# A change to a kernel

A Trainium2 kernel in raw Bass. Each change is traced through the code before it is run; then its result is given, and at the end why.

## The inputs

From the reference program:

~~~python
kernel_name = 'mk_vit_tower_d2_tok_img768_r4_accd10'
~~~

The reference program's inputs, by name, type and shape:

~~~text
x: float32 [4, 3, 224, 224]
L0_tok_conv_w: float32 [192, 3, 4, 4]
L0_tok_conv_b: float32 [192]
L0_tok_k_w: float32 [96, 192]
L0_tok_k_b: float32 [96]
L0_tok_v_w: float32 [96, 192]
L0_tok_v_b: float32 [96]
L0_tok_q_w: float32 [96, 192]
L0_tok_q_b: float32 [96]
L0_tok_proj_w: float32 [192, 96]
L0_tok_proj_b: float32 [192]
L0_attn_Wq: float32 [192, 64]
L0_attn_Wk: float32 [192, 64]
L0_attn_Wv: float32 [192, 192]
L0_attn_Wf: float32 [192, 64]
L0_attn_bf: float32 [64]
L0_attn_Wo: float32 [192, 192]
L0_attn_gamma: float32 [192]
L0_attn_beta: float32 [192]
L0_ffn_w1: float32 [192, 96]
L0_ffn_b1: float32 [96]
L0_ffn_w2: float32 [96, 8]
L0_ffn_b2: float32 [8]
L0_ffn_down_w: float32 [8, 192, 256]
L0_ffn_down_b: float32 [8, 256]
L0_ffn_up_w: float32 [8, 256, 192]
L0_ffn_gamma: float32 [192]
L0_ffn_beta: float32 [192]
L1_attn_w_qkv: float32 [576, 192]
L1_attn_w_proj: float32 [192, 192]
L1_attn_b_proj: float32 [192]
L1_ffn_w_in: float32 [1024, 192]
L1_ffn_g_in: float32 [192]
L1_ffn_w_out: float32 [192, 512]
L1_ffn_g_out: float32 [512]
~~~

## The kernel

This version passes the check below. Parts that the changes do not touch are left out, as marked.

~~~python
from contextlib import ExitStack
import concourse.bass as bass
from concourse import mybir
F32 = mybir.dt.float32
F32R = mybir.dt.float32r
BF16 = mybir.dt.bfloat16
U32 = mybir.dt.uint32
I32 = mybir.dt.int32
ACT = mybir.ActivationFunctionType
ALU = mybir.AluOpType
AX = mybir.AxisListType
B = 4
TOK = 3136
D = 192
KC = 96
T = 112
TPI = TOK // T
NT = B * TPI
CH = 448
TPC = CH // T
# ... lines 21 to 35 left out
Y_SLOT = 7
REST_UNIT = 18
# ... lines 38 to 43 stand in the diff
def allocator(nc, ctx, held=None):
    def sb(name, shape, dt=F32):
        return ctx.enter_context(nc.sbuf_tensor(name, shape, dt))
    def ps(name, shape, dt=F32):
        return ctx.enter_context(nc.psum_tensor(name, shape, dt))
    def sem(name):
        s = ctx.enter_context(nc.semaphore(name))
        if held is not None:
            held.append(s)
        return s
    return sb, ps, sem
def mixer_phase(nc, ins, h, bns, eye, held):
    with ExitStack() as ctx:
        sb, ps, sem = allocator(nc, ctx, held)
# ... lines 58 to 87 left out
        w_in = sem("w_in")
# ... lines 89 to 99 left out
        y_out = sem("y_out")
# ... lines 101 to 111 left out
        dvec = sem("dvec")
        proj_rden = sem("proj_rden")
        stat_out = sem("stat_out")
# ... lines 115 to 146 left out
        def _(pool):
# ... lines 148 to 153 left out
            def split(b):
# ... lines 155 to 197 left out
        def _(pe):
# ... lines 199 to 232 left out
            def shift(g):
# ... lines 234 to 436 left out
def finish_stats(nc, name, bns, mean, rstd, vtok, eps, held=(), own=None):
    with ExitStack() as ctx:
        sb, ps, sem = allocator(nc, ctx, own)
# ... lines 440 to 457 left out
        def _(dve):
            nc.vector.tensor_tensor(mean[:], bns[:, :, 1], bns[:, :, 4], ALU.add).then_inc(done, 1)
            nc.vector.tensor_tensor(dif[:], bns[:, :, 1], bns[:, :, 4], ALU.subtract).then_inc(done, 1)
            nc.vector.tensor_tensor(var[:], bns[:, :, 2], bns[:, :, 5], ALU.add).then_inc(done, 1)
            dve.wait_ge(done, 3)
            nc.vector.tensor_scalar(mean[:], mean[:], 0.5, None, ALU.mult).then_inc(done, 1)
# ... lines 464 to 471 left out
            def link(ins):
                count[0] = count[0] + 1
                ins.then_inc(done, 1)
                dve.wait_ge(done, count[0])
# ... lines 476 to 482 stand in the diff
    VS = D + 2
    G3 = 3
    with ExitStack() as ctx:
        sb, ps, sem = allocator(nc, ctx, held)
# ... lines 487 to 490 left out
        wo = sb("wo", [KC, 2, D])
        betb = sb("betb", [KC, 2, T])
        brow = sb("brow2", [T, D])
        gam = sb("gam", [KC, 2])
# ... lines 495 to 516 left out
        bn = sb("bn2", [T, TPC, 6])
# ... lines 518 to 520 left out
        nT = sb("nT2", [KC, 2, CH])
        w1 = sb("w1_3", [KC, 2, KC])
        b1 = sb("b1_3", [KC, 1])
        w2 = sb("w2_3", [KC + 1, E])
        earlier = sb("before3", [T, T], F32R)
        all_rows = sb("ones3", [T, T], F32R)
        number = sb("number3", [T, E])
# ... lines 528 to 537 stand in the diff
        ex = sb("ex", [T, TPC, E])
        peak = sb("peak3", [T, TPC, 1])
        total = sb("total3", [T, TPC, 1])
        both = sb("both3", [T, TPC, 1])
        top = sb("top3", [T, TPC, E])
# ... lines 543 to 549 left out
        idx = [sb(f"idx3_{i}", [T, TPC * 2], U32) for i in range(G3)]
# ... lines 551 to 566 left out
        prt = pat[0:KC, 0:CH]
        plg = pat[:, CH:CH + TPC * E]
        prk = pat[:, 0:(TPC + 1) * E]
        names = ("w_in", "w_ready", "brow_mm", "minus_out", "xn_ready", "xtr_mm", "xn_half", "xH_out", "xL_out", "wx_in", "wx_high", "wx_low", "qk_mm", "ff_mm", "v_mm",
                 "v_out", "bias_out", "ntr_mm", "nT_out", "wo_mm", "h_out", "gate_in", "gate_out", "elu_in", "elu_out",
                 "cum_out", "dec_out", "qk_out", "ktr_mm", "ktok_out", "at_mm", "at_out", "st_mm", "snap_out",
                 "num_mm", "hhc", "hh_out", "agg_out", "rst_out", "h_half", "dvec", "poolc")
# ... lines 574 to 580 stand in the diff
        NR = 7
        def here(g):
            return 0 <= g < NC
        @block.sync
        def _(sp):
            sp.dma_start(wx[:], ins["wx"]).then_inc(S["wx_in"], 16)
            for dst, name in ((bff, "bff"), (gam, "gam2"),
                              (bet, "bet2"), (sgn, "sgn"), (mask, "mask")):
                sp.dma_start(dst[:], ins[name]).then_inc(S["w_in"], 16)
            sp.dma_start(wo[:], ins["wo2"]).then_inc(S["w_in"], 16)
            for dst, name in ((w1[:], "w1"), (b1[:], "b1"), (w2[:], "w2"), (before[:], "before"),
                              (number[:], "number"), (region[:], "region"), (steps[:], "steps")):
                sp.dma_start(dst, ins[name]).then_inc(R["w_in"], 16)
            for half in range(2):
                sp.dma_start(down[:, :, 2 + half, :].bitcast(F32), ins["down"][:, half]).then_inc(down_in[half], 16)
            sp.wait_ge(R["w_ready"], 2)
            for n in range(E - 1):
                r0 = E * REGION + n * CH
                sp.dma_start(rows_in[r0:r0 + CH].rearrange("(p q) d -> p (q d)", p=T), zero[:]).then_inc(
                    R["filled"], 16)
            sp.wait_ge(R["map_out"], 1)
            for e in range(E):
                r0 = sp.value_load(fill[0:1, e:e + 1], min_val=0, max_val=ROWS - CH)
                sp.dma_start(rows_in[bass.ds(r0, CH)].rearrange("(p q) d -> p (q d)", p=T), zero[:]).then_inc(
                    R["filled"], 16)
            sp.wait_ge(R["filled"], 16 * (2 * E - 1))
        @block.gpsimd
        def _(pool):
            for n, (buf, value) in enumerate(((ones[:], 1.0), (eps5[:], 1e-5), (mhalf[:], -0.5),
                                              (vt[:, :, D:V1], 1.0), (qt[M:128], 0.0), (kt[M:128], 0.0),
                                              (ktok[:, :, M:128], 0.0))):
                nc.gpsimd.memset(buf, value).then_inc(S["w_ready"], 1)
                pool.wait_ge(S["w_ready"], n + 1)
            for n, (buf, value) in enumerate(((r1[KC:KC + 1], 1.0), (zero[:], 0.0))):
                nc.gpsimd.memset(buf, value).then_inc(R["w_ready"], 1)
                pool.wait_ge(R["w_ready"], n + 1)
            def factor(g):
                if g:
                    pool.wait_ge(S["rst_out"], g)
                pool.wait_ge(S["agg_out"], g + 1)
# ... lines 621 to 623 left out
            def factor_route(r):
                if r:
                    pool.wait_ge(R["rstd_out"], r)
                pool.wait_ge(R["agg_out"], r + 1)
                nc.gpsimd.tensor_tensor(veps3[:], agg3[:, :, 1], eps5[:], ALU.add).then_inc(R["veps_out"], 1)
# ... lines 629 to 649 stand in the diff
                    pool.wait_ge(R["high"], 2)
                    nc.gpsimd.memset(down[64:128, :, 3, :].bitcast(F32), 0.0).then_inc(R["cleared"], 1)
                    pool.wait_ge(R["cleared"], 1)
            pool.wait_ge(R["split"], 2)
            for i in range(G3):
                pool.wait_ge(scattered[i], 16 * 2 * TPC * len(range(i, NC, G3)))
        @block.tensor
        def _(pe):
            pe.wait_ge(S["w_in"], 16 * 6)
            pe.wait_ge(S["w_ready"], 8)
# ... lines 660 to 662 left out
            pe.wait_ge(S["w_ready"], 9)
# ... lines 664 to 666 left out
            pe.wait_ge(S["w_ready"], 10)
            def transpose_x(g):
# ... lines 669 to 675 left out
                mm.then_inc(S["xtr_mm"], 1)
            def project(g):
                pe.wait_ge(S["xL_out"], g + 1)
# ... lines 679 to 686 left out
            def values(g):
# ... lines 688 to 690 left out
                for q in range(TPC):
                    ts = slice(q * T, (q + 1) * T)
# ... lines 693 to 822 left out
        def _(act):
            nc.scalar.preload_act_table_set("natural_log_exp_and_others")
            act.wait_ge(S["minus_out"], 1)
            def normalise(g, tiles):
                if 0 in tiles and g >= 2:
                    act.wait_ge(S["xtr_mm"], g - 1)
                for q in tiles:
                    t = g * TPC + q
                    ac = nc.scalar.activation(xn[g % 2][:, q, 0:D], h[:, t, :], ACT.Identity, bias=minus[:, t:t + 1],
# ... lines 832 to 836 left out
            def normalise_route(r, tiles):
# ... lines 838 to 842 left out
                for q in tiles:
                    t = r * TPC + q
                    ac = nc.scalar.activation(x[:, q, 0:D], h[:, t, :], ACT.Identity, bias=minus[:, t:t + 1],
# ... lines 846 to 864 left out
            def gate(g):
# ... lines 866 to 891 left out
            def high(half):
# ... lines 893 to 946 left out
        def _(dve):
# ... lines 948 to 951 left out
            for c in range(2):
                ts = nc.vector.tensor_scalar(betb[:, c, :], ones[0:KC, 0:T], bet[:, c:c + 1], None, ALU.mult)
# ... lines 954 to 956 left out
            for c in range(2):
                ts = nc.vector.tensor_scalar(wo[:, c, :], wo[:, c, :], gam[:, c:c + 1], None, ALU.mult)
            ts.then_inc(S["w_ready"], 1)
            dve.wait_ge(S["brow_mm"], 2)
            for c in range(2):
                ts = nc.vector.scalar_tensor_tensor(wo[:, c, :], pqk[0:KC, 0:D], -1.0 / D, wo[:, c, :],
# ... lines 963 to 969 left out
            def sums_out(g):
                dve.wait_ge(S["num_mm"], g + 1)
                two = [pvo[:, i, 0:2 * VS].rearrange("p (q v) -> p q v", q=2) for i in range(2)]
                for i in range(2):
                    ts = nc.vector.tensor_scalar(den[:, 2 * i:2 * i + 2, :], two[i][:, :, D:V1], 1e-6, None, ALU.add)
# ... lines 975 to 978 left out
                for q in range(TPC):
                    ts = nc.vector.tensor_scalar(hh[:, q, :], two[q // 2][:, q % 2, 0:D], den[:, q, :], None, ALU.mult)
                ts.then_inc(S["hh_out"], 1)
            def sums_stats(g, tiles):
                dve.wait_ge(S["hh_out"], g + 1)
                for q in tiles:
                    bs = nc.vector.bn_stats(bn[:, q, :], hh[:, q, :])
# ... lines 986 to 992 left out
            def gate_in(g):
                dve.wait_ge(S["ff_mm"], g + 1)
                nc.vector.tensor_scalar(gates[:], pff[:, 0:CH], bff[:], ZMIN, ALU.add, ALU.max).then_inc(S["gate_in"], 1)
# ... lines 996 to 1003 left out
                nc.vector.tensor_copy(tail[:], cum[:, CH - 1:CH]).then_inc(S["dvec"], 1)
# ... lines 1005 to 1008 left out
                nc.vector.scalar_tensor_tensor(elu[:], pqk[:, 0:CH], 0.0, elu[:], ALU.max, ALU.add).then_inc(S["dvec"], 1)
# ... lines 1010 to 1031 left out
            def take_stats(g):
                dve.wait_ge(S["bias_out"], g + 1)
                for q in range(TPC):
                    bs = nc.vector.bn_stats(bns[:, g * TPC + q, :], h[:, g * TPC + q, :])
                bs.then_inc(R["stat_out"], 1)
                dve.wait_ge(R["stat_out"], g + 1)
                for q in range(TPC):
                    ag = nc.vector.bn_aggr(agg3[:, q, :], bns[:, g * TPC + q, :])
                ag.then_inc(R["agg_out"], 1)
            def offset(r):
                dve.wait_ge(R["rstd_out"], r + 1)
                ts = slice(r * TPC, (r + 1) * TPC)
# ... lines 1044 to 1046 left out
            def link(ins):
                links[0] = links[0] + 1
                ins.then_inc(R["dvec"], 1)
                dve.wait_ge(R["dvec"], links[0])
# ... lines 1051 to 1057 left out
            def largest(r):
                dve.wait_ge(R["ex_out"], r + 1)
                nc.vector.tensor_reduce(total[:, :, 0], ex[:], AX.X, ALU.add)
                for q in range(TPC):
                    mx = nc.vector.max(top[:, q, :], ex[:, q, :])
                link(mx)
                nc.vector.tensor_tensor(both[:], top[:, :, 0:1], top[:, :, 1:2], ALU.add)
            def choose(r):
                for q in range(TPC):
                    mx = nc.vector.max_index(which[:, q, :], top[:, q, :], ex[:, q, :])
                link(mx)
                link(nc.vector.tensor_tensor(pick[:], number[:].unsqueeze(1).unsqueeze(1).broadcast_to([T, TPC, 2, E]),
                                             which[:, :, 0:2].unsqueeze(3).broadcast_to([T, TPC, 2, E]), ALU.is_equal))
                nc.vector.tensor_tensor(sel[:], pick[:, :, 0, :], pick[:, :, 1, :], ALU.add).then_inc(R["sel_out"], 1)
# ... lines 1072 to 1079 stand in the diff
                                        run[:].unsqueeze(1).broadcast_to([T, TPC, E]), ALU.add).then_inc(R["pos_out"], 1)
                dve.wait_ge(R["pos_out"], r + 1)
                nc.vector.tensor_tensor(run[:], prk[:, TPC * E:(TPC + 1) * E], run[:], ALU.add).then_inc(R["rank_out"], 1)
            def places(r):
                link(nc.vector.tensor_tensor(spot[:], pick[:], pos[:].unsqueeze(2).broadcast_to([T, TPC, 2, E]), ALU.mult))
                link(nc.vector.tensor_reduce(row[:], spot[:].rearrange("p q k e -> p (q k) e"), AX.X, ALU.add))
                nc.vector.tensor_copy(idx[r % G3][:], row[:]).then_inc(R["idx_out"], 1)
                link(nc.vector.tensor_copy(slot[:, r * 2 * TPC:(r + 1) * 2 * TPC], row[:]))
            def split_low(half):
                rows = slice(0, 64 if half == 1 else 128)
                dve.wait_ge(R["high"], half + 1)
                lo = down[rows, :, 2 + half, :]
                nc.vector.tensor_tensor(lo, lo.bitcast(F32), down[rows, :, half, :].bitcast(F32),
                                        ALU.subtract).then_inc(R["split"], 1)
            def map_tiles():
                nc.vector.tensor_copy(fill[:], run[0:1]).then_inc(R["map_out"], 1)
# ... lines 1096 to 1107 left out
                nc.vector.tensor_scalar(tile_e[:], which_e[:], float(E - 1), None, ALU.min).then_inc(R["map_out"], 1)
                link(nc.vector.tensor_tensor(gone_t[:], steps[0:1], gone_t[:], ALU.subtract))
                link(nc.vector.tensor_scalar(which_e[:], which_e[:], float(REGION), None, ALU.mult))
                nc.vector.scalar_tensor_tensor(tile_r[:], gone_t[:], float(CH), which_e[:], ALU.mult,
                                               ALU.add).then_inc(R["map_out"], 1)
# ... lines 1113 to 1125 left out
            dve.wait_ge(R["w_in"], 16 * NR)
# ... lines 1127 to 1129 left out
            for g in range(NC + 3):
# ... lines 1131 to 1147 left out
                    sums_out(g)
                if here(g - 1):
# ... lines 1150 to 1155 stand in the diff
                    gate_in(g + 1)
                    elu_in(g + 1)
# ... lines 1158 to 1166 left out
                if here(g + 1):
                    q_and_k(g + 1)
# ... lines 1169 to 1182 stand in the diff
        with ExitStack() as inner:
            sbi, _, _ = allocator(nc, inner)
            tile_e = sbi("tile_e", [1, 64], I32)
# ... lines 1186 to 1203 stand in the diff
        z = [sb(f"z3_{m}", [128, CH]) for m in range(2)]
        zh = [[sb(f"zh{i}{m}", [128, CH], F32R) for m in range(2)] for i in range(2)]
        zl = [[sb(f"zl{i}{m}", [128, CH], F32R) for m in range(2)] for i in range(2)]
        yb = [sb(f"yb3_{i}", [T, TPC, D]) for i in range(2)]
        moved = sb("moved3", [T, NT * 2])
        jump = [sb(f"jump3_{i}", [T, NT * 2]) for i in range(2)]
# ... lines 1210 to 1216 stand in the diff
        wd_in = [sem(f"wd_in{i}_3b") for i in range(2)]
        up_in = [sem(f"up_in{i}_3b") for i in range(2)]
        block = ctx.enter_context(nc.Block())
        def tiles(eng, tile):
# ... lines 1221 to 1225 left out
            for t in (NTILE - 2, NTILE - 1):
                tile(t, t % 2, t // 2, last=(t == NTILE - 1), enter=False)
        def after(t, n):
            return not isinstance(t, int) or t >= n
        @block.sync
        def _(sp):
            sp.dma_start(downb[:], ins["downb"]).then_inc(S["w_in"], 16)
            def rows(ap, t):
                r0 = sp.value_load(tile_r[0:1, bass.ds(t, 1)], min_val=0, max_val=ROWS - CH)
                return ap[bass.ds(r0, CH)].rearrange("(p q) d -> p (q d)", p=T)
            def load(t, i):
                src = rows(rows_in, t)
# ... lines 1238 to 1243 stand in the diff
                src = down[:].bitcast(F32)[:, bass.ds(e, 1)].rearrange("p e w d -> p (e w d)")
                if after(t, 2):
                    sp.wait_ge(S["w_in"], 16)
                    sp.wait_ge(S["down_mm"], 2 * t - 2)
                sp.dma_start(wd[i][:].bitcast(F32).rearrange("p w d -> p (w d)"), src).then_inc(wd_in[i], 16)
            def tile(t, i, n, last=False, enter=True):
# ... lines 1250 to 1265 left out
        def _(pe):
            def expert(t):
                return pe.value_load(tile_e[0:1, bass.ds(t, 1)], min_val=0, max_val=E - 1)
            def front(t, i, n):
                pe.wait_ge(x_in[i], 16 * (n + 1))
                if not isinstance(t, int) or t > 0:
                    pe.wait_ge(S["xL_out"], t)
# ... lines 1273 to 1275 left out
                mm.then_inc(S["xtr_mm"], 1)
            def down_product(t, i, n):
                pe.wait_ge(wd_in[i], 16 * (n + 1))
                pe.wait_ge(S["xL_out"], t + 1)
                for m in range(2):
                    if not isinstance(t, int) or t > 0:
                        pe.wait_ge(S["z_out"], 2 * t - 1 + m)
# ... lines 1283 to 1314 left out
        def _(act):
# ... lines 1316 to 1322 left out
            def gelu(t, i):
                e = act.value_load(tile_e[0:1, bass.ds(t, 1)], min_val=0, max_val=E - 1)
                for m in range(2):
                    bias = downb[:, bass.ds(2 * e + m, 1)]
# ... lines 1327 to 1329 left out
                    act.wait_ge(S["down_mm"], 2 * t + m + 1)
                    nc.scalar.activation(z[m][:], pz[m][:, 0:CH], ACT.Gelu, bias=bias)
                    nc.scalar.activation(zh[i][m][:], pz[m][:, 0:CH], ACT.Gelu, bias=bias).then_inc(S["z_out"], 1)
            def store(t, i):
                act.wait_ge(S["w_in"], 16)
                act.wait_ge(S["y_out"], 2 * t + 2)
                act.dma_start(rows_out[bass.ds(t * CH, CH)].rearrange("(p q) d -> p (q d)", p=T),
                              yb[i][:].rearrange("p q d -> p (q d)")).then_inc(y_store[i], 16)
# ... lines 1338 to 1343 left out
            def high(half):
                act.wait_ge(up_in[half], 16)
                nc.scalar.copy(uph[:, half * E:(half + 1) * E, :],
                               upl[:, half * E:(half + 1) * E, :].bitcast(F32)).then_inc(S["high"], 1)
# ... lines 1348 to 1354 left out
        def _(pool):
            def tile(t, i, n, last=False, enter=True):
                for m in range(2):
                    if m or not isinstance(t, int) or t > 0:
                        pool.wait_ge(S["zl_out"], 2 * t + m)
                    pool.wait_ge(S["z_out"], 2 * t + m + 1)
                    nc.gpsimd.tensor_tensor(zl[i][m][:], z[m][:], zh[i][m][:].bitcast(F32),
                                            ALU.subtract).then_inc(S["zl_out"], 1)
            tiles(pool, tile)
        @block.vector
        def _(dve):
            def take_low(t, i):
                dve.wait_ge(S["xT_out"], t + 1)
# ... lines 1368 to 1380 stand in the diff
                    step[0] = step[0] + 1
                    ins.then_inc(S["dvec"], 1)
                    dve.wait_ge(S["dvec"], step[0])
                link(nc.vector.tensor_scalar(moved[:], slot[:], float(REGION), shift[:, 1:2], ALU.is_ge, ALU.mult))
                for e in range(2, E):
                    nc.vector.tensor_scalar(jump[e % 2][:], slot[:], float(e * REGION), shift[:, e:e + 1], ALU.is_ge,
                                            ALU.mult).then_inc(S["dvec"], 1)
                    step[0] = step[0] + 1
                    dve.wait_ge(S["dvec"], step[0])
                    link(nc.vector.tensor_tensor(moved[:], moved[:], jump[e % 2][:], ALU.add))
                nc.vector.tensor_tensor(place[:], slot[:], moved[:], ALU.add)
            def tile(t, i, n, last=False, enter=True):
                if not last:
# ... lines 1394 to 1399 stand in the diff
                dve.wait_ge(S["high"], half + 1)
                lo = upl[:, half * E:(half + 1) * E, :]
# ... lines 1402 to 1412 stand in the diff
    COLS = (slice(0, 128), slice(128, D))
    ROWS4 = (128, RB)
    with ExitStack() as ctx:
        sb, ps, sem = allocator(nc, ctx)
        gam = sb("gam3", [T, D])
# ... lines 1418 to 1425 stand in the diff
        veps = sb("veps3", [T, TPC])
        rst = sb("rst3", [T, TPC])
        off = sb("off3", [T, TPC])
# ... lines 1429 to 1452 left out
        kvT = [sb(f"kvT4_{i}", [r, r]) for i, r in enumerate(ROWS4)]
        m1 = sb("m1_4", [128, 2, D])
        wimg = sb("wimg4", [128, 2, D])
        ptr = ps("ptr4", [128, 2, 512])
# ... lines 1457 to 1463 stand in the diff
                 "wi_mm", "wi_out", "o_mm", "h_out", "dvec", "split")
        S = {n: sem(f"{n}_4") for n in names}
# ... lines 1466 to 1472 stand in the diff
        def _(sp):
            sp.dma_start(gam[:], ins["gam3"]).then_inc(S["e_in"], 16)
            sp.dma_start(bet[:], ins["bet3"]).then_inc(S["e_in"], 16)
            for dst, name in ((wT[:], "wT4"), (wq[:], "wq4"), (wpT[:], "wpT4"), (heads[:], "heads"),
                              (wimg[RB:RB + 1, 1, :], "bproj4")):
                sp.dma_start(dst, ins[name]).then_inc(S["w_in"], 16)
        @block.gpsimd
        def _(pool):
            for n, (buf, value) in enumerate(((eps5[:], 1e-5), (mhalf[:], -0.5), (xTB[RB:RB + 1], 1.0),
# ... lines 1482 to 1496 stand in the diff
                pool.wait_ge(S["veps_out"], g + 1)
# ... lines 1498 to 1500 left out
            def factor4(g):
# ... lines 1502 to 1505 left out
                    pool.wait_ge(S["xn_ready"], g)
# ... lines 1507 to 1517 stand in the diff
        def _(pe):
            pe.wait_ge(S["w_in"], 16 * NW)
            pe.wait_ge(S["w_ready"], 4)
            def transposes(g):
                pe.wait_ge(S["xn_ready"], g + 1)
                if g:
                    pe.wait_ge(S["xT_out"], g)
                    pe.wait_ge(S["xL_out"], g)
                for q in range(TPC):
                    for i in range(2):
                        mm = pe.transpose(ptr[:, i, q * T:(q + 1) * T], xn[g % 2][:, q, i * 128:(i + 1) * 128],
                                          eye[0:T, 0:T])
                mm.then_inc(S["xtr_mm"], 1)
# ... lines 1531 to 1539 left out
            def q_and_k(g, b, c):
                for m in range(3):
                    if m == 0:
                        pe.wait_ge(S["xL_out"], g + 1)
# ... lines 1544 to 1557 left out
            def map_out(n):
                if n % CPI == 0:
                    pe.wait_ge(S["wi_out"], n // CPI + 1)
                for r in range(2):
                    pe.wait_ge(S["h_out"], 2 * n + r + 1)
                    for i in range(2):
                        ts = slice((2 * r + i) * T, (2 * r + i + 1) * T)
# ... lines 1565 to 1607 left out
            for s in range(NC):
# ... lines 1609 to 1623 left out
                if s == 0:
                    pe.wait_ge(S["split"], 4)
                q_and_k(s, b, c)
            turn_gram(B - 1)
            map_out(NC - LATE)
            keys_map(B - 1)
            map_out(NC - LATE + 1)
# ... lines 1631 to 1633 left out
            for n in range(NC - LATE + 2, NC):
                map_out(n)
        @block.scalar
        def _(act):
            nc.scalar.preload_act_table(ACT.Abs)
# ... lines 1639 to 1645 stand in the diff
                act.wait_ge(S["off_out"], g + 1)
# ... lines 1647 to 1653 stand in the diff
                act.wait_ge(S["off4_out"], g + 1)
                if g >= 2:
                    act.wait_ge(S["g_mm"], g - 1)
                for cols, src in ((slice(0, D), slice(0, D)), (slice(D, 256), slice(128, D))):
                    for q in range(TPC):
                        t = g * TPC + q
                        ac = nc.scalar.activation(xn[g % 2][:, q, cols], h[:, t, src], ACT.Identity,
                                                  bias=off4[:, q:q + 1], scale=rst4[:, q:q + 1])
                ac.then_inc(S["xn_ready"], 1)
            def high(g):
                act.wait_ge(S["xtr_mm"], g + 1)
                nc.scalar.copy(xh[:, :, :], ptr[:, :, 0:CH]).then_inc(S["xH_out"], 1)
            def copies(g):
                if g >= RING:
                    act.wait_ge(S["o_mm"], 2 * (g - RING) + 2)
                act.wait_ge(S["xL_out"], g + 1)
                nc.scalar.copy(xTA[:, g % RING, :], ptr[:, 0, 0:CH])
                nc.scalar.copy(xTB[0:RB, g % RING, :], ptr[0:RB, 1, 0:CH]).then_inc(S["xT_out"], 1)
# ... lines 1672 to 1677 left out
            for s in range(-LEAD, NC):
                b, c = divmod(s, CPI)
                if s >= 0:
                    high(s)
                if here(s + 2):
                    rows_normed(s + 2)
                if here(s + 1):
                    normalise(s + 1)
# ... lines 1686 to 1693 stand in the diff
                        act.wait_ge(S["g_mm"], CPI * (b + 1))
                        if b:
                            act.wait_ge(S["t2_mm"], b)
                        nc.scalar.copy(gsb[:, 0, :], pg[0][:, 0:D])
# ... lines 1698 to 1718 stand in the diff
                    ag = nc.vector.bn_aggr(agg[:, q, :], bn[:, q, :])
                ag.then_inc(S["agg_out"], 1)
            def offset(g):
                dve.wait_ge(S["rst_out"], g + 1)
                nc.vector.scalar_tensor_tensor(off[:], agg[:, :, 0], -1.0, rst[:], ALU.mult,
                                               ALU.mult).then_inc(S["off_out"], 1)
            def add_moe(g):
                hs = h[:, g * TPC:(g + 1) * TPC, :]
                dve.wait_ge(S["nrm_out"], g + 1)
                nc.vector.tensor_tensor(yf[:], yf[:], gam[:].unsqueeze(1).broadcast_to([T, TPC, D]),
# ... lines 1729 to 1732 left out
                nc.vector.tensor_tensor(hs, hs, yf[:], ALU.add).then_inc(S["hm_out"], 1)
                dve.wait_ge(S["hm_out"], g + 1)
                for q in range(TPC):
                    bs = nc.vector.bn_stats(bn4[:, q, :], h[:, g * TPC + q, :])
                bs.then_inc(S["stat4_out"], 1)
# ... lines 1738 to 1745 left out
            def low(g):
                dve.wait_ge(S["xH_out"], g + 1)
                nc.vector.tensor_tensor(xl[:], ptr[:, 0, 0:CH], xh[:, 0, :].bitcast(F32), ALU.subtract)
                nc.vector.tensor_tensor(xh[64:128, 1, :], ptr[64:128, 1, 0:CH], xh[64:128, 1, :].bitcast(F32),
                                        ALU.subtract).then_inc(S["xL_out"], 1)
# ... lines 1751 to 1767 left out
            def link(ins):
                links[0] = links[0] + 1
                ins.then_inc(S["dvec"], 1)
                dve.wait_ge(S["dvec"], links[0])
# ... lines 1772 to 1792 left out
            def map_projected(b):
                dve.wait_ge(S["m1_mm"], b + 1)
                for i, r in enumerate(ROWS4):
                    ts = nc.vector.tensor_scalar(m1[0:r, i, :], two(i, D), scale[0:r, i:i + 1], None, ALU.mult)
                ts.then_inc(S["m1_out"], 1)
# ... lines 1798 to 1802 left out
            def split_weights():
                for dst, src in ((slice(0, D), slice(0, D)), (slice(D, 256), slice(D + 128, 2 * D)),
                                 (slice(256, 2 * D), slice(D, D + 128))):
                    nc.vector.tensor_copy(wh[:, :, dst], wT[:, :, src]).then_inc(S["split"], 1)
                dve.wait_ge(S["split"], 3)
# ... lines 1808 to 1812 left out
                tt.then_inc(S["split"], 1)
            dve.sem_inc(S["h_out"], 2)
            dve.wait_ge(S["w_in"], 16 * NW)
            split_weights()
            dve.wait_ge(S["e_in"], 32)
            for s in range(-3, NC):
# ... lines 1819 to 1825 left out
                if s >= CPI and c == 0:
                    gram_turned(b - 1)
# ... lines 1828 to 1834 stand in the diff
                    map_projected(b - 1)
                if here(s + 2):
# ... lines 1837 to 1856 left out
def bit_ffn_phase(nc, ins, h, bns, mean, rstd, var, eye, out):
    HID = 512
    MAGIC = 12582912.0
    with ExitStack() as ctx:
        sb, ps, sem = allocator(nc, ctx)
# ... lines 1862 to 1877 left out
        xr = sb("xr5", [T, TPC, D])
# ... lines 1879 to 1886 left out
        yg = sb("yg5", [T, TPC, HID])
# ... lines 1888 to 1905 left out
        S = {n: sem(f"{n}_5") for n in names}
# ... lines 1907 to 2004 left out
        def _(act):
# ... lines 2006 to 2024 left out
            def scaled_y(g):
                act.wait_ge(S["s2_out"], g + 1)
                for q in (0, 1):
                    ac = nc.scalar.activation(yr[:, q, :], yg[:, q, :], ACT.Copy, bias=MAGIC, scale=s2[:, q:q + 1])
# ... lines 2029 to 2062 left out
        def _(dve):
# ... lines 2064 to 2073 left out
            def link(ins):
                step[0] = step[0] + 1
                ins.then_inc(S["dvec"], 1)
                dve.wait_ge(S["dvec"], step[0])
# ... lines 2078 to 2084 left out
            nc.vector.tensor_tensor(fac[:], fac[:], rstd[:], ALU.mult).then_inc(S["w_ready"], 1)
# ... lines 2086 to 2099 left out
            nc.vector.tensor_scalar(winq[:], win[:], -1.0, None, ALU.max).then_inc(S["w_ready"], 1)
            link(nc.vector.tensor_scalar(wout[:], wout[:], wsc[:, 3:4], MAGIC, ALU.mult, ALU.add))
            link(nc.vector.tensor_scalar(wout[:], wout[:], MAGIC, 1.0, ALU.subtract, ALU.min))
            nc.vector.tensor_scalar(woutq[:], wout[:], -1.0, None, ALU.max).then_inc(S["w_ready"], 1)
# ... lines 2104 to 2162 left out
            def result(g, pair):
# ... lines 2164 to 2167 left out
                for i in range(2):
                    q = 2 * pair + i
                    st = nc.vector.scalar_tensor_tensor(ho[:, q, :], po[:, i * D:(i + 1) * D], d2[:, q:q + 1],
# ... lines 2171 to 2196 left out
def vit_tower(nc, ins, out):
    with ExitStack() as ctx:
        sb, ps, sem = allocator(nc, ctx)
        h = sb("h", [T, NT, D])
        bns = sb("bns", [T, NT, 6])
        eye = sb("eye", [128, 128])
        mean = sb("mean", [T, NT])
        rstd = sb("rstd", [T, NT])
        var = sb("var", [T, NT])
        minus = sb("minus", [T, NT])
        scattered = [sem(f"scattered{i}_3") for i in range(3)]
# ... lines 2208 to 2280 left out
    arrays, ins = {}, {}
# ... lines 2282 to 2284 left out
        ins[name] = nc.dram_tensor(f"in_{name}", a.shape, mybir.dt.from_np(a.dtype), kind="ExternalInput").ap()
# ... lines 2286 to 2289 left out
~~~

## The check

Each version is built for the chip and then run in the instruction-level simulator with its race detector on. The run must end, and the outputs must be finite and agree with the reference within bounds. A version can fail by a data race, a semaphore race, a deadlock, NaN or inf, wrong values, a read of memory that it has not written, or a refusal by the build. The simulator fills memory that was never written with NaN and refuses most reads of bytes that still belong to an earlier tile. The race detector takes semaphore waits and drains, with what follows from them, as order. Queue order serves between TensorE's matmuls and transposes, except in the row-tile case below; on another engine it does not order a compute instruction's write after an earlier compute instruction's read, whatever the distance. It also counts as data races, when nothing orders them, two engines on one PSUM bank and 32-partition quadrant, reads included; two matmuls from different row tiles of one tiling mode into one bank and quadrant; and two Pool instructions in which different Q7 cores both read or both write the same 16 partitions, the cores being counted from each operand's start partition. A wait on an engine's compute instruction covers its earlier compute instructions. Most reads of SBUF or PSUM bytes last written under another tensor's name are refused, padding included.

## Change 1, to the kernel above

~~~diff
--- before.py
+++ after.py
@@ -38,6 +38,7 @@
 SLOTS = 13
 E = 8
 HID = 256
+ROW = 260
 REGION = TOK * B + CH
 NTILE = 2 * TOK * B // CH + E - 1
 ROWS = E * REGION + (E - 1) * CH
@@ -476,7 +477,7 @@
             dve.wait_ge(ready, 1)
             dve.wait_ge(rooted, 1)
             inverse_root(nc, dve, link, rstd[:], var[:], root[:], dif[:])
-def attend_route_phase(nc, ins, h, bns, mean, rstd, minus, eye, held, gate, slot, shift, tile_e, tile_r, down,
+def attend_route_phase(nc, ins, h, bns, mean, rstd, minus, eye, held, slot, shift, tile_e, tile_r, down,
                        rows_in, scattered):
     M = 64
     V1 = D + 1
@@ -528,10 +529,11 @@
         before = sb("before_in3", [T, T])
         region = sb("region3", [T, E])
         steps = sb("steps3", [T, 64])
-        zero = sb("zero3", [T, TPC * 256])
+        zero = sb("zero3", [T, TPC * ROW])
         agg3 = sb("agg3r", [T, TPC, 2])
         veps3 = sb("veps3r", [T, TPC])
-        xr = [sb(f"xr3_{i}", [T, TPC, 256]) for i in range(G3)]
+        xr = [sb(f"xr3_{i}", [T, TPC, ROW]) for i in range(G3)]
+        gate = [sb(f"gate3_{i}", [T, TPC, 2]) for i in range(2)]
         xrT = sb("xrT3", [KC, 2, CH])
         r1 = sb("r1", [KC + 1, CH])
         lg = sb("lg", [T, TPC, E])
@@ -574,7 +576,8 @@
         S = {n: sem(f"{n}_2") for n in names}
         route_names = ("w_in", "w_ready", "down_in", "high", "split", "cleared", "ranks_ready", "stat_out", "agg_out", "veps_out", "rstd_out", "off_out",
                        "half_out", "xr_ready", "rtr_mm", "rT_out", "r1_mm", "r1_out", "lg_mm", "mx_out", "lg_out",
-                       "ex_out", "sel_out", "rank_mm", "pos_out", "rank_out", "idx_out", "dvec", "map_out", "filled")
+                       "ex_out", "sel_out", "rank_mm", "pos_out", "rank_out", "idx_out", "dvec", "map_out", "filled",
+                       "gate_out", "gate_in")
         R = {n: sem(f"{n}_3") for n in route_names}
         down_in = [sem(f"down_in{i}_3") for i in range(2)]
         block = ctx.enter_context(nc.Block())
@@ -629,21 +632,25 @@
                 pool.wait_ge(R["veps_out"], r + 1)
                 nc.gpsimd.tensor_tensor(rstd[:, r * TPC:(r + 1) * TPC], veps3[:], mhalf[:], ALU.pow).then_inc(
                     R["rstd_out"], 1)
-            def scatter(r, tiles):
-                if 0 in tiles:
-                    pool.wait_ge(R["idx_out"], r + 1)
-                for q in tiles:
-                    for k in range(2):
-                        nc.gpsimd.indirect_dma_start(
-                            rows_in, bass.IndirectOffsetOnAxis(ap=idx[r % G3][:, 2 * q + k:2 * q + k + 1], axis=0),
-                            xr[r % G3][:, q, :], None).then_inc(scattered[r % G3], 16)
+            def scatter(r, k):
+                pool.wait_ge(R["gate_out"], r + 1)
+                pool.wait_ge(R["xr_ready"], r + 1)
+                if k:
+                    pool.wait_ge(scattered[r % G3], 16 * (2 * TPC * (r // G3) + TPC))
+                nc.gpsimd.tensor_copy(xr[r % G3][:, :, 256:257], gate[r % 2][:, :, k:k + 1]).then_inc(R["gate_in"], 1)
+                pool.wait_ge(R["gate_in"], 2 * r + k + 1)
+                pool.wait_ge(R["idx_out"], r + 1)
+                for q in range(TPC):
+                    nc.gpsimd.indirect_dma_start(
+                        rows_in, bass.IndirectOffsetOnAxis(ap=idx[r % G3][:, 2 * q + k:2 * q + k + 1], axis=0),
+                        xr[r % G3][:, q, :], None).then_inc(scattered[r % G3], 16)
             for g in range(NC + 4):
                 if here(g - 4):
-                    scatter(g - 4, (0, 1))
+                    scatter(g - 4, 0)
                 if here(g - 1):
                     factor(g - 1)
                 if here(g - 4):
-                    scatter(g - 4, (2, 3))
+                    scatter(g - 4, 1)
                 if here(g - 1):
                     factor_route(g - 1)
                 if g == NC + 2:
@@ -1072,8 +1079,10 @@
             def share(r):
                 link(nc.vector.scalar_tensor_tensor(both[:], total[:], 1e-8, both[:], ALU.mult, ALU.add))
                 link(nc.vector.reciprocal(both[:], both[:]))
-                link(nc.vector.tensor_tensor(gate[:, r * TPC:(r + 1) * TPC, :], top[:, :, 0:2],
-                                             both[:].broadcast_to([T, TPC, 2]), ALU.mult))
+                if r >= 2:
+                    dve.wait_ge(R["gate_in"], 2 * r - 2)
+                nc.vector.tensor_tensor(gate[r % 2][:], top[:, :, 0:2], both[:].broadcast_to([T, TPC, 2]),
+                                        ALU.mult).then_inc(R["gate_out"], 1)
             def take_rank(r):
                 dve.wait_ge(R["rank_mm"], r + 1)
                 nc.vector.tensor_tensor(pos[:], prk[:, 0:TPC * E].rearrange("p (q e) -> p q e", e=E),
@@ -1150,6 +1159,7 @@
                     offset(g - 1)
                 if here(g - 3):
                     places(g - 3)
+                    share(g - 3)
                 if g == NC + 2:
                     map_tiles()
                 if here(g + 1):
@@ -1169,14 +1179,11 @@
                 if here(g):
                     sums_stats(g, (2, 3))
                     sums_aggr(g)
-                if here(g - 3):
-                    share(g - 3)
 def expert_phases(nc, ins, h, bns, mean, rstd, minus, eye, held, scattered):
     with ExitStack() as ctx:
         sb, ps, sem = allocator(nc, ctx)
-        rows_in = nc.dram_tensor("rows_in", [ROWS, 256], F32, kind="Internal").ap()
+        rows_in = nc.dram_tensor("rows_in", [ROWS, ROW], F32, kind="Internal").ap()
         rows_out = nc.dram_tensor("rows_out", [NTILE * CH, D], F32, kind="Internal").ap()
-        gate = sb("gate3", [T, NT, 2])
         slot = sb("slot3", [T, NT * 2])
         place = sb("place3", [T, NT * 2], U32)
         shift = sb("shift3", [T, E])
@@ -1186,18 +1193,19 @@
             tile_r = sbi("tile_r", [1, 64], I32)
             down = sbi("down", [128, E, 4, HID], F32R)
             route_sems = []
-            attend_route_phase(nc, ins, h, bns, mean, rstd, minus, eye, route_sems, gate, slot, shift, tile_e, tile_r,
+            attend_route_phase(nc, ins, h, bns, mean, rstd, minus, eye, route_sems, slot, shift, tile_e, tile_r,
                                down, rows_in, scattered)
             tile_phase(nc, ins, eye, down, slot, place, shift, tile_e, tile_r, rows_in, rows_out,
                        held + route_sems)
-        linear_attention_phase(nc, ins, h, bns, rstd, minus, eye, gate, place, rows_out)
+        linear_attention_phase(nc, ins, h, bns, rstd, minus, eye, place, rows_out)
 def tile_phase(nc, ins, eye, down, slot, place, shift, tile_e, tile_r, rows_in, rows_out, held):
     with ExitStack() as ctx:
         sb, ps, sem = allocator(nc, ctx)
         uph = sb("uph", [128, E * 2, D], F32R)
         upl = sb("upl", [128, E * 2, D], F32R)
         downb = sb("downb", [128, 2 * E])
-        xb = [sb(f"xb3_{i}", [T, TPC, 256]) for i in range(2)]
+        xb = [sb(f"xb3_{i}", [T, TPC, ROW]) for i in range(2)]
+        gate = [sb(f"gate3b_{i}", [T, TPC, 1]) for i in range(2)]
         xth = [sb(f"xth3b_{i}", [128, 2, CH], F32R) for i in range(2)]
         xtl = [sb(f"xtl3b_{i}", [128, CH], F32R) for i in range(2)]
         wd = [sb(f"wd3_{i}", [128, 4, HID], F32R) for i in range(2)]
@@ -1210,7 +1218,7 @@
         ptr = ps("ptr3b", [128, 2, 512])
         pz = [ps(f"pz{m}", [128, 512]) for m in range(2)]
         py = [ps(f"py3_{i}", [T, 2, 512]) for i in range(2)]
-        names = ("w_in", "xtr_mm", "xT_out", "xL_out", "down_mm", "z_out", "zl_out", "up_mm", "y_out", "dvec", "high", "split")
+        names = ("w_in", "xtr_mm", "xT_out", "xL_out", "down_mm", "z_out", "zl_out", "up_mm", "y_out", "dvec", "high", "split", "gate_out")
         S = {n: sem(f"{n}_3b") for n in names}
         x_in = [sem(f"x_in{i}_3b") for i in range(2)]
         y_store = [sem(f"y_store{i}_3b") for i in range(2)]
@@ -1238,6 +1246,7 @@
                 if after(t, 2):
                     sp.wait_ge(S["w_in"], 16)
                     sp.wait_ge(S["xtr_mm"], t - 1)
+                    sp.wait_ge(S["gate_out"], t - 1)
                 sp.dma_start(xb[i][:].rearrange("p q d -> p (q d)"), src).then_inc(x_in[i], 16)
             def load_down(t, i):
                 e = sp.value_load(tile_e[0:1, bass.ds(t, 1)], min_val=0, max_val=E - 1)
@@ -1368,13 +1377,21 @@
                 nc.vector.tensor_tensor(xtl[i][:], ptr[:, 0, 0:CH], xth[i][:, 0, :].bitcast(F32), ALU.subtract)
                 nc.vector.tensor_tensor(xth[i][64:128, 1, :], ptr[64:128, 1, 0:CH], xth[i][64:128, 1, :].bitcast(F32),
                                         ALU.subtract).then_inc(S["xL_out"], 1)
+            def take_gate(t, i):
+                dve.wait_ge(S["xtr_mm"], t + 1)
+                if not isinstance(t, int) or t >= 2:
+                    dve.wait_ge(S["y_out"], 2 * t - 2)
+                nc.vector.tensor_copy(gate[i][:], xb[i][:, :, 256:257]).then_inc(S["gate_out"], 1)
             def take_y(t, i, n):
+                dve.wait_ge(S["gate_out"], t + 1)
                 if not isinstance(t, int) or t >= 2:
                     dve.wait_ge(y_store[i], 16 * n)
                 for pair in range(2):
                     dve.wait_ge(S["up_mm"], 2 * t + pair + 1)
-                    nc.vector.tensor_copy(yb[i][:, 2 * pair:2 * pair + 2, :].rearrange("p q d -> p (q d)"),
-                                          py[i][:, pair, 0:2 * D]).then_inc(S["y_out"], 1)
+                    for q in (2 * pair, 2 * pair + 1):
+                        ts = nc.vector.tensor_scalar(yb[i][:, q, :], py[i][:, pair, (q % 2) * D:(q % 2 + 1) * D],
+                                                     gate[i][:, q, :], None, ALU.mult)
+                    ts.then_inc(S["y_out"], 1)
             def compact():
                 step = [0]
                 def link(ins):
@@ -1394,6 +1411,8 @@
                     take_low(t + 1, 1 - i)
                 if not isinstance(t, int) or t > 0:
                     take_y(t - 1, 1 - i, n + i - 1)
+                if not last:
+                    take_gate(t + 1, 1 - i)
                 if isinstance(t, int) and t == 2:
                     compact()
             def split_low(half):
@@ -1402,11 +1421,12 @@
                 nc.vector.tensor_tensor(lo, lo.bitcast(F32), uph[:, half * E:(half + 1) * E, :].bitcast(F32),
                                         ALU.subtract).then_inc(S["split"], 1)
             take_low(0, 0)
+            take_gate(0, 0)
             split_low(0)
             split_low(1)
             tiles(dve, tile)
             take_y(NTILE - 1, (NTILE - 1) % 2, (NTILE - 1) // 2)
-def linear_attention_phase(nc, ins, h, bns, rstd, minus, eye, gate, place, rows_out):
+def linear_attention_phase(nc, ins, h, bns, rstd, minus, eye, place, rows_out):
     RB = D - 128
     LATE = CPI + 2
     RING = LATE + 1
@@ -1418,8 +1438,7 @@
         bet = sb("bet3", [T, D])
         eps5 = sb("eps5_3", [T, TPC])
         mhalf = sb("mhalf_3", [T, TPC])
-        yg = [sb(f"yg3_{i}", [T, TPC, 2, D]) for i in range(2)]
-        acc = [sb(f"acc3_{i}", [T, TPC, D]) for i in range(3)]
+        acc = [sb(f"acc3_{i}", [T, TPC, D]) for i in range(4)]
         yf = sb("yf3", [T, TPC, D])
         bn = sb("bn3", [T, TPC, 6])
         agg = sb("agg3", [T, TPC, 2])
@@ -1457,7 +1476,7 @@
         pqk = [ps(f"pqk4_{i}", [128, 512]) for i in range(2)]
         pg = [ps(f"pg4_{i}", [128, 512]) for i in range(2)]
         po = ps("po4", [T, 2, 512])
-        names = ("e_in", "w_in", "w_ready", "xa_out", "half_out", "acc_out", "stat_out", "agg_out", "veps_out",
+        names = ("e_in", "w_in", "w_ready", "xa_out", "stat_out", "agg_out", "veps_out",
                  "rst_out", "off_out", "nrm_out", "dvec3", "hm_out", "stat4_out", "agg4_out", "veps4_out", "rst4_out",
                  "off4_out", "xn_ready", "xtr_mm", "xH_out", "xL_out", "xT_out", "qk_mm", "b_sum", "a_sum",
                  "g_mm", "g_out", "gt_mm", "gt_out", "t2_mm", "t2_out", "kv_mm", "kv_out", "m1_mm", "m1_out",
@@ -1466,7 +1485,7 @@
         gathered = [sem(f"gathered{i}_4") for i in range(2)]
         block = ctx.enter_context(nc.Block())
         NW = 5
-        LEAD = 4
+        LEAD = 5
         def here(g):
             return 0 <= g < NC
         @block.sync
@@ -1482,15 +1501,16 @@
                                               (wl[64:128, 1, :].bitcast(F32), 0.0))):
                 nc.gpsimd.memset(buf, value).then_inc(S["w_ready"], 1)
                 pool.wait_ge(S["w_ready"], n + 1)
-            def gather_rows(g, tiles):
-                if 0 in tiles and g >= 2:
-                    pool.wait_ge(S["acc_out"], g - 1)
-                for q in tiles:
-                    for k in range(2):
-                        c = g * 2 * TPC + 2 * q + k
-                        nc.gpsimd.indirect_dma_start(yg[g % 2][:, q, k, :], None, rows_out,
-                                                     bass.IndirectOffsetOnAxis(ap=place[:, c:c + 1], axis=0)
-                                                     ).then_inc(gathered[g % 2], 16)
+            def gather_rows(g, k):
+                if k:
+                    pool.wait_ge(gathered[g % 2], 16 * (2 * TPC * (g // 2) + TPC))
+                else:
+                    pool.wait_ge(S["xa_out"], g + 1)
+                for q in range(TPC):
+                    c = g * 2 * TPC + 2 * q + k
+                    nc.gpsimd.indirect_dma_start(acc[g % 4][:, q, :], None, rows_out,
+                                                 bass.IndirectOffsetOnAxis(ap=place[:, c:c + 1], axis=0),
+                                                 compute_op=ALU.add).then_inc(gathered[g % 2], 16)
             def factor(g):
                 pool.wait_ge(S["agg_out"], g + 1)
                 nc.gpsimd.tensor_tensor(veps[:], agg[:, :, 1], eps5[:], ALU.add).then_inc(S["veps_out"], 1)
@@ -1507,11 +1527,11 @@
                 nc.gpsimd.tensor_tensor(rst4[:], veps4[:], mhalf[:], ALU.pow).then_inc(S["rst4_out"], 1)
             for s in range(-LEAD, NC):
                 if here(s + 4):
-                    gather_rows(s + 4, (0, 1, 2))
+                    gather_rows(s + 4, 0)
                 if here(s + 3):
                     factor(s + 3)
                 if here(s + 4):
-                    gather_rows(s + 4, (3,))
+                    gather_rows(s + 4, 1)
                 if here(s + 2):
                     factor4(s + 2)
         @block.tensor
@@ -1639,7 +1659,7 @@
             def rows_entered(g):
                 for q in range(TPC):
                     t = g * TPC + q
-                    ac = nc.scalar.activation(acc[g % 3][:, q, :], h[:, t, :], ACT.Identity, bias=minus[:, t:t + 1],
+                    ac = nc.scalar.activation(acc[g % 4][:, q, :], h[:, t, :], ACT.Identity, bias=minus[:, t:t + 1],
                                               scale=rstd[:, t:t + 1])
                 ac.then_inc(S["xa_out"], 1)
             def rows_normed(g):
@@ -1647,7 +1667,7 @@
                 if g:
                     act.wait_ge(S["hm_out"], g)
                 for q in range(TPC):
-                    ac = nc.scalar.activation(yf[:, q, :], acc[g % 3][:, q, :], ACT.Identity, bias=off[:, q:q + 1],
+                    ac = nc.scalar.activation(yf[:, q, :], acc[g % 4][:, q, :], ACT.Identity, bias=off[:, q:q + 1],
                                               scale=rst[:, q:q + 1])
                 ac.then_inc(S["nrm_out"], 1)
             def normalise(g):
@@ -1686,8 +1706,8 @@
                 if s >= 0:
                     copies(s)
                     magnitudes(s, c, 0)
-                if here(s + 4):
-                    rows_entered(s + 4)
+                if here(s + 5):
+                    rows_entered(s + 5)
                 if s >= 0:
                     magnitudes(s, c, 2)
                     if c == CPI - 1:
@@ -1698,21 +1718,10 @@
                         nc.scalar.copy(gsb[0:RB, 1, 128:D], pg[1][0:RB, 0:RB]).then_inc(S["g_out"], 1)
         @block.vector
         def _(dve):
-            def add_experts(g):
-                dve.wait_ge(S["xa_out"], g + 1)
+            def take_experts(g):
                 dve.wait_ge(gathered[g % 2], 16 * 2 * TPC * (g // 2 + 1))
-                for k in range(2):
-                    for q in range(TPC):
-                        st = nc.vector.scalar_tensor_tensor(acc[g % 3][:, q, :], yg[g % 2][:, q, k, :],
-                                                            gate[:, g * TPC + q, k:k + 1], acc[g % 3][:, q, :],
-                                                            ALU.mult, ALU.add)
-                    if k == 0:
-                        st.then_inc(S["half_out"], 1)
-                        dve.wait_ge(S["half_out"], g + 1)
-                st.then_inc(S["acc_out"], 1)
-                dve.wait_ge(S["acc_out"], g + 1)
-                for q in range(TPC):
-                    bs = nc.vector.bn_stats(bn[:, q, :], acc[g % 3][:, q, :])
+                for q in range(TPC):
+                    bs = nc.vector.bn_stats(bn[:, q, :], acc[g % 4][:, q, :])
                 bs.then_inc(S["stat_out"], 1)
                 dve.wait_ge(S["stat_out"], g + 1)
                 for q in range(TPC):
@@ -1828,7 +1837,7 @@
                 if here(s + 2):
                     offset(s + 2)
                 if here(s + 3):
-                    add_experts(s + 3)
+                    take_experts(s + 3)
                 if s >= CPI and c == 0:
                     keys_mapped(b - 1)
                 if s >= CPI and c == 1:
~~~

### Trace

1. The diff, hunk by hunk.
- `ROW = 260`: `rows_in`, `zero`, `xr` and `xb` widen from 256 to 260 columns.
- Route phase: the global `gate` goes. New are `gate[0..1]` [T, TPC, 2] and `R["gate_out"]`, `R["gate_in"]`.
- `scatter(r, k)`: Pool copies gate k into column 256 of `xr[r % 3]`, then issues four scatters of the whole row.
- `share`: writes `gate[r % 2]` and moves to just after `places(g - 3)`.
- Tile phase: `gate3b` [T, TPC, 1], `S["gate_out"]`, `take_gate`, and a gated `take_y`. `load` gains a wait.
- Last phase: `yg`, `half_out` and `acc_out` go. `acc` has 4 slots, `LEAD = 5`, gathers accumulate into `acc`, `rows_entered(s + 5)`, and `take_experts` keeps only the statistics.

Constants: TPC = 448/112 = 4, NT = 112, NC = 112/4 = 28, G3 = 3.

2. Who writes columns 256..259 of `xr`?
- The scatter source is `xr[r % G3][:, q, :]`, all 260 columns of a [112, 4, 260] tensor.
- The new Pool copy writes `xr[r % G3][:, :, 256:257]`, one column.
- The printed ScalarE writer in `normalise_route` writes `x[:, q, 0:D]`, columns 0..191. The lines after 846 are left out. They are not in the diff, so they were written for a 256-wide tensor. The twin code in the last phase fills `slice(0, D)` and `slice(D, 256)` with explicit bounds.
- The Pool memsets are printed in full: `ones`, `eps5`, `mhalf`, `vt`, `qt`, `kt`, `ktok`, `r1[KC:KC + 1]`, `zero`. `xr` is not among them, and the diff adds no memset.
- So columns 257, 258 and 259 have no printed writer under `xr3_i`, and the first `scatter(0, 0)` at g = 4 reads 12 such bytes per row.

3. What do those bytes hold?
- `attend_route_phase` allocates after `mixer_phase` and `finish_stats` have closed their `ExitStack`, so its tensors begin in space those phases released.
- The three `xr` tensors take 4·260·4 = 4160 bytes per partition each, in the middle of this phase's list.
- Bytes the mixer wrote under its own names are refused on a read, padding included.
- The mixer's allocations (lines 58 to 87) are left out, so the overlap cannot be summed.
- If the mixer never reached those bytes, they hold NaN. The NaN would travel `rows_in` → `xb` columns 257..259. The printed consumers are `xb[i][:, :, 256:257]` and the transposes, whose lines are left out and unchanged. NaN would then not reach an output.
- Either way the scatter reads memory this phase has not written. The check lists such a read as a failure.

4. Overwriting column 256 between k = 0 and k = 1.
- r = 0, k = 1 waits `scattered[0] >= 16·(0 + 4) = 64`. Only the four k = 0 scatters are issued, so 64 is the full count.
- r = 3 waits 16·(8 + 4) = 192: eight scatters from r = 0 plus four.
- r = 27 (slot 0, r // 3 = 9) waits 16·76 = 1216.
- The closing wait, 16·8·len(range(i, 28, 3)), still matches eight scatters per chunk.
- For k = 0 at r = 3, the earlier readers are the k = 1 scatters of r = 0. The copy waits `xr_ready >= 4`. ScalarE's refill of `xr[0]` needed the scatters of r = 0 complete in the passing code too. That wait sits in lines 838 to 842, left out, and the count per chunk is unchanged.

5. The `gate[r % 2]` ring.
- `gate_in` reaches 2r + k + 1 after the copy (r, k).
- `share(2)` waits for `gate_in >= 2`, meaning both copies of r = 0, the last reader of `gate[0]`. `share(27)` waits for 52, both copies of r = 25.
- Pool reads after `gate_out >= r + 1`. The scatters follow `gate_in` and `idx_out` waits.
- Can the two engines lock? VectorE at g runs `share(g - 3)` and needs the copies of g − 5, which Pool issues at its g − 1. Pool at g needs `share(g - 4)`, from VectorE's g − 1. Both dependences point backwards.
- A new stall exists: Pool waits for DMA completion before `factor_route(g - 1)`, but those DMAs are already issued.

6. The moved `share`.
- It reads `top`, `both` and `total` of chunk g − 3.
- `places(g - 3)` has three links, which cover the unlinked `both` write in `largest`, provided that runs earlier.
- The final multiply is no longer followed by `link`. The next `largest` writes `top` and `both` after this read. The order needs a VectorE wait that covers this multiply, or an explicit drain, in between.
- The calls between them lie partly in lines 1131 to 1168, left out. `sums_stats` waits on `hh_out`, VectorE's own count, so cover is likely but not shown.

7. Tile phase.
- `take_gate(t)` reads `xb[i]` after `xtr_mm >= t + 1`. TensorE raises that only after its `x_in` wait, so the load has landed.
- `load(t)` waits `gate_out >= t - 1`. For t = 2 that is 1, from `take_gate(0, 0)`.
- The rewrite of `gate[i]` waits `y_out >= 2t - 2`. `take_gate(2)` in tile 1 follows `take_y(0)`, which gives 2.
- `take_y(t)` waits `gate_out >= t + 1`, issued one tile earlier. `y_out` still rises by two per tile.
- The operands are one fp32 PSUM tensor and an SBUF [T, 1] scalar, which is legal on VectorE.
- Filler rows carry gate 0 from the widened `zero`, which is memset whole.

8. Last phase.
- `gather_rows(g, 0)` waits `xa_out >= g + 1`. k = 1 waits for the four earlier accumulates (64 for g = 0, 192 for g = 2). The Trainium skill, "DMA: Bandwidth & Descriptors", says an accumulating DMA must wait for the earlier DMA's semaphore and must come from GpSimd. Both hold.
- Are the semaphore counts ambiguous? Gather g + 2 starts after Pool's `factor(g)`, which waited `agg_out >= g + 1`. That follows VectorE's wait for 16·8·(g // 2 + 1), so no later increment can meet that wait.
- Reuse of `acc[g % 4]`: at ScalarE's step s, `rows_entered(s + 5)` overwrites the slot of chunk s + 1, read by `rows_normed(s + 1)` one step earlier. `rows_normed(s + 2)` waits `hm_out >= s + 2`, which follows `nrm_out >= s + 2`. That orders the write after the read, and after VectorE's statistics on the same slot.
- Start: ScalarE at s = −5 gives `xa_out` = 1, and Pool at s = −4 needs 1.
- Whether the builder takes `compute_op` on an indirect gather is not printed.

9. Weighing. The semaphore arithmetic closes in all three phases. The unlinked `share` is a possible race that depends on omitted lines. The read of `xr[0][:, q, 257:260]` happens on every schedule, at the first scatter, before the later phases run. The forecast is a refused read of unwritten or foreign bytes. A pass needs those bytes to be untouched and copied without complaint, or written by an omitted line.

Verdict before the run: it reads memory that it has not written, or goes out of bounds (chance of passing: 30 in 100).

### Result

The version read memory that it had not written, or went out of bounds.

~~~text
RuntimeError: Attempt to read data for sbuf tensor xr3_0 (id: 101) accessed memory that's partially uninitialized
~~~

## Trying a fix

Steps 2 and 3 found it. `xr3_0` in the message is `xr[0]`; the scatter reads all `ROW = 260` columns, while 256 was the old width and the Pool copy adds column 256. Columns 257 to 259 hold nothing, so a width of 257 suffices.

~~~diff
--- before.py
+++ after.py
@@ -39,5 +39,5 @@
 E = 8
 HID = 256
-ROW = 260
+ROW = 257
 REGION = TOK * B + CH
 NTILE = 2 * TOK * B // CH + E - 1
~~~

At 257 columns the old 256 plus the gate column fill each `xr` row, and `rows_in`, `zero` and `xb` shrink with it. No wait, count or semaphore changes, and SBUF need only falls. Rows become 1028 bytes, still whole fp32 words. What remains is what the early stop hid: the unlinked last read in `share`, the gated `take_y`, and the accumulating gathers. Their printed counts close, so a pass is more likely than not. Chance of passing: 68 in 100.

The patched version passed the check.

The run confirms that every byte the scatter reads is now written, columns 192 to 255 included, whose writer is left out. It was not run on a chip. The patch cures the fault by removing the bytes instead of hiding them. It gives up the three spare columns, so a row is 1028 bytes and no longer a multiple of 16. No order is added. The run reported no race at the unlinked `share`; nothing tested that hunk alone.

## Why change 1 failed

The check's rule decides: a DMA's read of SBUF bytes that the version has not written fails, whether or not a later consumer uses it. Before the change the same source line read a 256-wide row with no such tail.

On a chip (not run) the stale bytes would travel through `rows_in` into `xb`, where the new read takes only `256:257`. The transposes of `xb` are left out but unchanged, so likely only the checker objects.

The trace in hindsight. Step 2 decided it, though its list of Pool memsets, called complete, omits the printed one on `down`, which does not touch `xr`.

Step 3's conclusion held. The route past the scatter in its NaN branch was not reached, and the runs do not test it. Its overlap question rested on left-out mixer allocations; the message says partially uninitialized.

Steps 2, 4 and 6 rested partly on left-out lines. The patched version differs only in `ROW`, so it keeps the unlinked multiply in `share` (step 6) with no race reported, and the build accepts `compute_op` on the gather (step 8). Both are settled for the check only. In step 6, the wait in `sums_stats(g, (2, 3))` gives no cover for the multiply of `share(g - 3)`: the `hh_out` count it waits for comes from `sums_out(g)`, issued earlier in the same turn. Step 7 miscounts in "issued one tile earlier": for t of 1 or more, `take_gate(t)` is issued in tile t − 1, and `take_y(t)` in tile t + 1 or, for the last t, after the tiles; the wait is met all the same.

To carry over. When a change pads a row to carry an extra column and a DMA still moves the whole row, list a writer for every column of the new width, padding included, before the first transfer.
